# A change to a kernel

A Trainium2 kernel in raw Bass. Each change is traced through the code before it is run; then its result is given, and at the end why.

## The inputs

From the reference program:

~~~python
kernel_name = 'mk_cond_resid_d1_seqx_r4_55f2ae'
~~~

The reference program's inputs, by name, type and shape:

~~~text
x: float32 [128, 64, 256]
cond_256: float32 [128, 64]
L0_cond_Wq: float32 [256, 256]
L0_cond_Wk: float32 [256, 256]
L0_cond_Wv: float32 [256, 256]
L0_cond_Wo: float32 [256, 256]
L0_cond_g1w: float32 [256, 64]
L0_cond_g1b: float32 [256]
L0_cond_b1w: float32 [256, 64]
L0_cond_b1b: float32 [256]
L0_cond_g2w: float32 [256, 64]
L0_cond_g2b: float32 [256]
L0_cond_b2w: float32 [256, 64]
L0_cond_b2b: float32 [256]
L0_cond_gate_w: float32 [1024, 256]
L0_cond_hid_w: float32 [1024, 256]
L0_cond_out_w: float32 [256, 1024]
~~~

## The kernel

This version passes the check below. Parts that the changes do not touch are left out, as marked.

~~~python
from contextlib import ExitStack
import concourse.bass as bass
from concourse import mybir
ALU = mybir.AluOpType
ACT = mybir.ActivationFunctionType
AX_X = mybir.AxisListType.X
F32 = mybir.dt.float32
F32R = mybir.dt.float32r
P = 128
B, L, D = 128, 64, 256
DT = 64
HEADS, DH = 16, 16
HID = 4 * D
EPS = 1e-6
SEQS = 8
TOK = SEQS * L
TILES = B // SEQS
BLK = TOK // P
CH = D // P
PAIRS = HEADS // 2
ROWS = 2 * DH
CHUNKS = HID // P
TOGETHER = P // ROWS
# ... lines 24 to 26 left out
GATE, HIDDEN, Y, PAIR = 0, 1, 2, 4
def conditioned_block(nc, x, xT, condT, modT, attW, gateT, hidT, outT, consts, out):
    x_t = x.rearrange("(t k s) l c -> t (s l) k c", k=BLK, s=P // L)
    out_t = out.rearrange("(t k s) l c -> t (s l) k c", k=BLK, s=P // L)
    with ExitStack() as ctx:
        def sb(name, shape, dt=F32):
            return ctx.enter_context(nc.sbuf_tensor(name, shape, dt))
        def sem(name):
            return ctx.enter_context(nc.semaphore(name))
        ps = ctx.enter_context(nc.psum_tensor("ps", [P, 8, 512], F32))
# ... lines 37 to 55 left out
        minus_half = sb("minus_half", [P, BLK])
        x_in = sb("x_in", [P, BLK, D])
        ms1 = sb("ms1", [P, BLK])
        mse1 = sb("mse1", [P, BLK])
# ... lines 60 to 67 stand in the diff
        queries = sb("queries", [P, CH, TOK])
        keys = sb("keys", [P, CH, SEQS, 2, L])
        values = sb("values", [P, SEQS, PAIRS, ROWS])
        row_max = sb("row_max", [P, TOGETHER, SEQS])
# ... lines 72 to 89 left out
        h_hi = sb("h_hi", [P, KEPT, TOK], F32R)
        h_lo = sb("h_lo", [P, KEPT, TOK], F32R)
        consts_in, mod_in, att_w_in, gate_w_in, hid_w_in, out_w_in = map(
            sem, ["consts_in", "mod_in", "att_w_in", "gate_w_in", "hid_w_in", "out_w_in"])
# ... lines 94 to 100 stand in the diff
        q_mm, q_act_done, q_dve_done, k_mm, k_act_done, k_dve_done, v_mm, v_act_done, v_dve_done = map(
            sem, ["q_mm", "q_act_done", "q_dve_done", "k_mm", "k_act_done", "k_dve_done", "v_mm", "v_act_done",
                  "v_dve_done"])
        score_mm, max_done, shift_done, exp_done, summed, recip_done, divided, probsT_mm, probsT_done = map(
            sem, ["score_mm", "max_done", "shift_done", "exp_done", "summed", "recip_done", "divided", "probsT_mm",
                  "probsT_done"])
        pv_mm, zeros_set = sem("pv_mm"), sem("zeros_set")
        attT_hi_done, attT_lo_done, proj_mm, x1_done, sum_done = map(
            sem, ["attT_hi_done", "attT_lo_done", "proj_mm", "x1_done", "sum_done"])
        ms2_done, mse2_done, inv2_done, scaled2, scaled2_rest = map(
            sem, ["ms2_done", "mse2_done", "inv2_done", "scaled2", "scaled2_rest"])
        xT2_done, gained2, xn2_first, xn2_second, xn2_hi_done, xn2_lo_first, xn2_lo_second = map(
            sem, ["xT2_done", "gained2", "xn2_first", "xn2_second", "xn2_hi_done", "xn2_lo_first", "xn2_lo_second"])
        gate_mm, hid_mm, tanh_done, silu_done, h_done, h_hi_done, h_lo_done, down_mm, result_done = map(
            sem, ["gate_mm", "hid_mm", "tanh_done", "silu_done", "h_done", "h_hi_done", "h_lo_done",
                  "down_mm", "result_done"])
        def wait(eng, semaphore, count):
            if not isinstance(count, int) or count > 0:
                eng.wait_ge(semaphore, count)
# ... lines 120 to 127 left out
        def alone(t):
            return isinstance(t, int) and t == 0
        def bank_of(t, p):
            return GATE + p % TOGETHER if alone(t) and p >= TOGETHER else PAIR + p % TOGETHER
        def q_bank(u, c):
            return HIDDEN if alone(u) else PAIR + 3 * c
        def k_bank(u, c):
            return (GATE, Y)[c] if alone(u) else PAIR + 1 - c
        def v_bank(u, half):
            return Y + half if alone(u) else PAIR + half
        def att_bank(t, r):
            return PAIR + 2 if r else PAIR if alone(t) else HIDDEN
        def values_of(u, seq, head):
            return ps[seq * L:(seq + 1) * L, v_bank(u, 0):v_bank(u, 0) + 2, :].rearrange(
                "p a (k n h d) -> p (a k) n h d", k=2, h=2, d=DH)[:, :, :, head, :]
        def value_rows(seq, head):
# ... lines 144 to 147 left out
        def _(sp):
            sp.dma_start(x_in[:, :, :], x_t[0]).then_inc(x_loaded, 16)
            sp.dma_start(xT_in[:, :, :], xT[0]).then_inc(xT_loaded, 16)
            sp.dma_start(mod_w, modT).then_inc(mod_in, 16)
# ... lines 152 to 160 left out
            def iteration(t, attend, mlp, finish, ahead):
                if ahead:
                    sp.wait_ge(scaled1, t + 1)
                    sp.dma_start(xT_in[:, :, :], xT[t + 1]).then_inc(xT_loaded, 16)
                if finish and (attend or mlp):
                    sp.wait_ge(result_done, 2 * (t - 1))
                    sp.dma_start(out_t[t - 2], result[:, :, :]).then_inc(stored, 16)
                if finish and not (attend or mlp):
                    for half in range(2):
                        blocks = slice(2 * half, 2 * half + 2)
                        sp.wait_ge(result_done, 2 * (t - 1) - 1 + half)
                        sp.dma_start(out_t[t - 2, :, blocks, :], result[:, blocks, :]).then_inc(stored, 16)
                if ahead:
# ... lines 174 to 185 stand in the diff
        def _(pool):
            pool.memset(eps[:, :], EPS).then_inc(powers_set, 1)
            pool.memset(minus_half[:, :], -0.5).then_inc(powers_set, 1)
            pool.memset(values[:, :, :, :], 0.0).then_inc(zeros_set, 1)
            pool.wait_ge(powers_set, 2)
            def inverse_rms(u, ms, ms_done, mse, mse_done, inv, inv_done, read, count):
# ... lines 192 to 194 left out
                wait(pool, read, count)
                nc.gpsimd.tensor_tensor(inv[:, :], mse[:, :], minus_half[:, :], ALU.pow).then_inc(inv_done, 1)
            def low_norm1(u, c):
                pool.wait_ge(xn1_hi_done, CH * u + c + 1)
                wait(pool, v_mm, 2 * u)
                nc.gpsimd.tensor_tensor(xn1_lo[:, c, :], xn1[:, c, :], xn1_hi[:, c, :].bitcast(F32),
                                        ALU.subtract).then_inc(xn1_lo_done, 1)
            def low_norm2(u):
                pool.wait_ge(xn2_hi_done, CH * u + 1)
                wait(pool, hid_mm, CHUNKS * u)
                nc.gpsimd.tensor_tensor(xn2_lo[:, 0, :], xn2[:, 0, :], xn2_hi[:, 0, :].bitcast(F32),
                                        ALU.subtract).then_inc(xn2_lo_first, 1)
            def low_hidden(u, j):
                pool.wait_ge(h_hi_done, CHUNKS * u + j + 1)
                wait(pool, down_mm, CHUNKS * u + j - KEPT + 1)
                nc.gpsimd.tensor_tensor(h_lo[:, j % KEPT, :], h[:, j % 2, :], h_hi[:, j % KEPT, :].bitcast(F32),
                                        ALU.subtract).then_inc(h_lo_done, 1)
            def divide(t, p):
                pool.wait_ge(recip_done, PAIRS * t + p + 1)
# ... lines 214 to 220 stand in the diff
            pool.wait_ge(scaled1, 1)
            for part in range(2):
# ... lines 223 to 231 left out
                            hid_w_hi[:, :, :].rearrange("p c n -> p (c n)"), 0)
            def low_out_weights():
# ... lines 234 to 240 stand in the diff
            def sum_of_inputs(u):
                pool.wait_ge(x1_done, 2 * u + 2)
                wait(pool, result_done, 2 * u)
                nc.gpsimd.tensor_tensor(x_plus_x1[:, :, :], x1[:, :, :], x_res[:, :, :], ALU.add).then_inc(sum_done, 1)
            def first_tile(t, ahead):
# ... lines 246 to 315 stand in the diff
                low_hidden(u, 6)
                low_hidden(u, 7)
            def iteration(t, attend, mlp, finish, ahead):
# ... lines 319 to 330 left out
        def _(act):
# ... lines 332 to 357 left out
            def second_norm2(u):
                wait(act, xn2_lo_second, u)
                second_norm(u, 2, ps[:, HIDDEN, :], (xT2_done, CH * u + CH), xn2, xn2_second)
            def squares1(u):
                mean_squares(u, x_in, x_loaded, (16 * u + 16, 16 * u + 16), squares, (inv1_done, u), ms1, ms1_done)
            def squares2(u):
                mean_squares(u, x1, x1_done, (2 * u + 1, 2 * u + 2), x_scaled2, (xT2_done, CH * u), ms2, ms2_done)
# ... lines 365 to 368 left out
            def high_norm2(u, c):
                act.wait_ge((xn2_first, xn2_second)[c], u + 1)
                wait(act, hid_mm, CHUNKS * u)
                nc.scalar.copy(xn2_hi[:, c, :], xn2[:, c, :]).then_inc(xn2_hi_done, 1)
# ... lines 373 to 379 left out
            def first_queries(u):
                act.wait_ge(q_mm, CH * u + 1)
                nc.scalar.copy(queries[:, 0, :], ps[:, q_bank(u, 0), :]).then_inc(q_act_done, 1)
# ... lines 383 to 390 left out
            def tanh(u, j):
                act.wait_ge(gate_mm, CHUNKS * u + j + 1)
                wait(act, h_done, CHUNKS * u + j)
                nc.scalar.activation(act_g[:, :], ps[:, GATE, :], ACT.Tanh, scale=0.5).then_inc(tanh_done, 1)
            def high_hidden(u, j):
                act.wait_ge(h_done, CHUNKS * u + j + 1)
                wait(act, down_mm, CHUNKS * u + j - KEPT + 1)
                nc.scalar.copy(h_hi[:, j % KEPT, :], h[:, j % 2, :]).then_inc(h_hi_done, 1)
            def exp(t, p):
                act.wait_ge(shift_done, PAIRS * t + p + 1)
                own = probs[:, p % TOGETHER, :]
                nc.scalar.activation(own, own, ACT.Exp).then_inc(exp_done, 1)
            def keep_transposed(t, p):
                act.wait_ge(probsT_mm, PAIRS * t + p + 1)
                wait(act, pv_mm, ROUNDS * t + p // TOGETHER)
                nc.scalar.copy(probsT[:, p % TOGETHER, :], ps[:, bank_of(t, p), :]).then_inc(probsT_done, 1)
            def high_attention(t, r):
                act.wait_ge(pv_mm, ROUNDS * t + r + 1)
                wait(act, proj_mm, 2 * t)
                nc.scalar.copy(attT_hi[:, r, :], ps[:, att_bank(t, r), :]).then_inc(attT_hi_done, 1)
# ... lines 411 to 423 left out
            def high_hid_weights():
                high_weights(2, hid_w_in, 16, hid_w_hi[:, :, :].rearrange("p c n -> p (c n)"), 0)
            def high_out_weights():
                high_weights(3, out_w_in, 16, out_w_hi[:, :, :].rearrange("p j n -> p (j n)"), 1)
            def scale_second(t):
                act.wait_ge(inv2_done, t + 1)
                act.wait_ge(ms2_done, t + 1)
                for k in range(BLK // 2):
                    last = nc.scalar.activation(x_scaled2[:, k, :], x1[:, k, :], ACT.Copy, scale=inv2[:, k:k + 1])
                last.then_inc(scaled2, 1)
            def keep_input(t):
                wait(act, sum_done, t)
                act.wait_ge(x_loaded, 16 * t + 16)
# ... lines 437 to 476 stand in the diff
                exp(t, 0)
# ... lines 478 to 574 stand in the diff
                tanh(u, 4)
                high_hidden(u, 4)
                tanh(u, 5)
# ... lines 578 to 582 left out
            def iteration(t, attend, mlp, finish, ahead):
# ... lines 584 to 591 left out
                else:
                    last_tile(t, finish, ahead)
            over_tiles(act, iteration)
        @block.vector
# ... lines 596 to 607 stand in the diff
            def scale_second_rest(t):
                dve.wait_ge(inv2_done, t + 1)
                for k in range(BLK // 2, BLK):
                    last = nc.vector.tensor_scalar(x_scaled2[:, k, :], x1[:, k, :], inv2[:, k:k + 1], None, ALU.mult)
                last.then_inc(scaled2_rest, 1)
# ... lines 613 to 623 left out
            def first_norm1(u):
                gain(u, 0, xn1[:, 0, :], (scaled1, u + 1), xn1, gained1)
                add_shift(u, 1, xn1, gained1, xn1_first)
            def first_norm2(u):
                wait(dve, xn2_lo_first, u)
                gain(u, 2, ps[:, GATE, :], (xT2_done, CH * u + 1), xn2, gained2)
                add_shift(u, 3, xn2, gained2, xn2_first)
            def low_norm2(u):
                dve.wait_ge(xn2_hi_done, CH * u + 2)
                wait(dve, hid_mm, CHUNKS * u)
                nc.vector.tensor_tensor(xn2_lo[:, 1, :], xn2[:, 1, :], xn2_hi[:, 1, :].bitcast(F32),
                                        ALU.subtract).then_inc(xn2_lo_second, 1)
            def second_keys(u):
                dve.wait_ge(k_mm, CH * u + 2)
                for head in range(2):
                    last = nc.vector.tensor_scalar(
# ... lines 640 to 642 left out
            def second_queries(u):
                dve.wait_ge(q_mm, CH * u + 2)
                nc.vector.tensor_copy(queries[:, 1, :], ps[:, q_bank(u, 1), :]).then_inc(q_dve_done, 1)
            def second_values(u):
                dve.wait_ge(v_mm, 2 * u + 2)
                wait(dve, pv_mm, ROUNDS * u)
                if alone(u):
                    dve.wait_ge(zeros_set, 1)
                for head in range(2):
                    last = nc.vector.tensor_copy(value_rows(1, head), values_of(u, 1, head))
# ... lines 653 to 658 stand in the diff
            def shift(t, p):
                dve.wait_ge(max_done, PAIRS * t + p + 1)
                wait(dve, probsT_mm, PAIRS * t + p - TOGETHER + 1)
                nc.vector.tensor_tensor(probs[:, p % TOGETHER, :].rearrange("p (b k) -> p b k", k=L),
                                        ps[:, bank_of(t, p), :].rearrange("p (b k) -> p b k", k=L),
                                        row_max[:, p % TOGETHER, :].unsqueeze(2).to_broadcast([P, SEQS, L]),
                                        ALU.subtract).then_inc(shift_done, 1)
            def reciprocals(t, p):
                dve.wait_ge(exp_done, PAIRS * t + p + 1)
# ... lines 668 to 673 left out
            def low_attention(t, r):
# ... lines 675 to 678 left out
            def silu(u, j):
                dve.wait_ge(tanh_done, CHUNKS * u + j + 1)
                nc.vector.scalar_tensor_tensor(act_g[:, :], act_g[:, :], 1.0, ps[:, GATE, :],
                                               ALU.add, ALU.mult).then_inc(silu_done, 1)
# ... lines 683 to 722 left out
            def first_residual(t):
                wait(dve, sum_done, t)
                wait(dve, ms2_done, t)
# ... lines 726 to 728 left out
                for half in range(2):
                    dve.wait_ge(proj_mm, 2 * t + half + 1)
                    nc.vector.tensor_tensor(x1[:, 2 * half:2 * half + 2, :],
                                            ps[:, PAIR + 2 + half, :].rearrange("p (k n) -> p k n", k=2),
# ... lines 733 to 884 stand in the diff
                hidden(u, 2)
                silu(u, 3)
                hidden(u, 3)
# ... lines 888 to 908 left out
        def _(pe):
            def three_passes(dst, a_hi, a_lo, b_hi, b_lo, first, last, skip=False):
# ... lines 911 to 920 stand in the diff
                pe.wait_ge(scaled2, u + 1)
                pe.wait_ge(scaled2_rest, u + 1)
                pe.wait_ge(x1_done, 2 * u + 2)
                wait(pe, h_done, CHUNKS * u)
                if alone(u):
                    pe.wait_ge(probsT_done, TOGETHER + 2)
                for k in range(BLK):
                    last = nc.tensor.transpose(ps[:, GATE + c, k * P:(k + 1) * P],
                                               x_scaled2[:, k, c * P:(c + 1) * P], ident)
                last.then_inc(xT2_done, 1)
            def channel_major(m, c, dst):
# ... lines 932 to 935 left out
                for i in range(CH):
                    last = nc.tensor.matmul(dst, att_w_hi[:, m, i, w], xn1_lo[:, i, :], start=False, stop=i == CH - 1)
# ... lines 938 to 976 left out
            def scores(t, r):
# ... lines 978 to 993 left out
                for b in range(SEQS):
                    k, seq = divmod(b, 2)
                    for g in range(TOGETHER):
                        rows = slice(g * ROWS, g * ROWS + ROWS)
                        last = nc.tensor.matmul(ps[seq * L:(seq + 1) * L, bank_of(t, TOGETHER * r + g),
# ... lines 999 to 1002 left out
                last.then_inc(score_mm, 1)
            def transpose_probs(t, p):
                pe.wait_ge(divided, PAIRS * t + p + 1)
                for k in range(BLK):
# ... lines 1007 to 1013 stand in the diff
                        pe.wait_ge(v_act_done, 1)
# ... lines 1015 to 1020 stand in the diff
                        last = nc.tensor.matmul(ps[g * ROWS:(g + 1) * ROWS, att_bank(t, r), tok],
                                                values[:, b, TOGETHER * r + g, :], probsT[:, g, tok],
                                                start=True, stop=True)
                last.then_inc(pv_mm, 1)
            def gate(u, j):
                wait(pe, silu_done, CHUNKS * u + j)
# ... lines 1027 to 1037 left out
                for i in range(CH):
                    last = nc.tensor.matmul(ps[:, GATE, :], gate_w_hi[:, i, w], xn2_lo[:, i, :], start=False,
# ... lines 1040 to 1053 left out
            def down(u, j):
# ... lines 1055 to 1057 left out
                for k in range(BLK):
                    tok = slice(k * P, (k + 1) * P)
                    last = three_passes(ps[:, Y + k // 2, (k % 2) * D:(k % 2) * D + D],
# ... lines 1061 to 1063 left out
                last.then_inc(down_mm, 1)
            def gains_and_shifts(norm):
                for m in (2 * norm, 2 * norm + 1):
                    for c in range(CH):
                        at = ((m % 2) * CH + c) * B
                        nc.tensor.matmul(ps[:, Y + norm, at:at + B], mod_w[:, m, c * P:(c + 1) * P], cond_sb[:, :],
                                         start=True, stop=True).then_inc(mod_mm, 1)
# ... lines 1071 to 1077 stand in the diff
            pe.wait_ge(w_split, 1)
            project_k(0, 0)
            project_q(0, 0)
            def project_out(t, ahead):
                pe.wait_ge(attT_lo_done, ROUNDS * t + ROUNDS)
                if ahead:
                    pe.wait_ge(q_dve_done, t + 2)
                for k in range(BLK):
                    tok = slice(k * P, (k + 1) * P)
                    for c in range(CH):
                        last = three_passes(ps[:, PAIR + 2 + k // 2, (k % 2) * D:(k % 2) * D + D],
                                            attT_hi[:, c, tok], attT_lo[:, c, tok],
                                            att_w_hi[:, 3, c, :], att_w_lo[:, 3, c, :], c == 0, c == CH - 1)
                    if k % 2:
                        last.then_inc(proj_mm, 1)
            def first_tile(t, ahead):
# ... lines 1094 to 1122 stand in the diff
                gate(u, 0)
                hid(u, 0)
                gate(u, 1)
                hid(u, 1)
                down(u, 0)
                gate(u, 2)
                hid(u, 2)
                transpose_probs(t, 0)
# ... lines 1131 to 1167 stand in the diff
                u = t - 1
                scores(t, 0)
                gate(u, 0)
# ... lines 1171 to 1209 stand in the diff
                gate(u, 0)
# ... lines 1211 to 1234 stand in the diff
                if not mlp and attend:
                    first_tile(t, ahead)
# ... lines 1237 to 1272 left out
~~~

## The check

Each version is built for the chip and then run in the instruction-level simulator with its race detector on. The run must end, and the outputs must be finite and agree with the reference within bounds. A version can fail by a data race, a semaphore race, a deadlock, NaN or inf, wrong values, a read of memory that it has not written, or a refusal by the build. The simulator fills memory that was never written with NaN and refuses most reads of bytes that still belong to an earlier tile.

## Change 1, to the kernel above

~~~diff
--- before.py
+++ after.py
@@ -60,8 +60,6 @@
         inv1 = sb("inv1", [P, BLK])
         squares = sb("squares", [P, BLK, D])
         xT_in = sb("xT_in", [P, CH, TOK])
-        inv1_rows = nc.dram_tensor("inv1_rows", (BLK, P), F32, kind="Internal").ap()
-        inv1_all = sb("inv1_all", [P, TOK])
         xn1 = sb("xn1", [P, CH, TOK])
         xn1_hi = sb("xn1_hi", [P, CH, TOK], F32R)
         xn1_lo = sb("xn1_lo", [P, CH, TOK], F32R)
@@ -94,7 +92,7 @@
         w_hi_done, w_split = sem("w_hi_done"), sem("w_split")
         mod_mm, mod_done, table_loaded, powers_set = map(sem, ["mod_mm", "mod_done", "table_loaded", "powers_set"])
         x_loaded, xT_loaded, x_res_done, stored = sem("x_loaded"), sem("xT_loaded"), sem("x_res_done"), sem("stored")
-        inv1_out, inv1_in, inv1_mm = sem("inv1_out"), sem("inv1_in"), sem("inv1_mm")
+        inv1_mm = sem("inv1_mm")
         ms1_done, mse1_done, inv1_done, scaled1 = map(sem, ["ms1_done", "mse1_done", "inv1_done", "scaled1"])
         gained1, xn1_first, xn1_second, xn1_hi_done, xn1_lo_done = map(
             sem, ["gained1", "xn1_first", "xn1_second", "xn1_hi_done", "xn1_lo_done"])
@@ -174,12 +172,6 @@
                     sp.wait_ge(x_res_done, t + 1)
                     sp.wait_ge(ms1_done, t + 1)
                     sp.dma_start(x_in[:, :, :], x_t[t + 1]).then_inc(x_loaded, 16)
-                    sp.wait_ge(inv1_done, t + 2)
-                    sp.dma_start(inv1_rows.rearrange("k p -> p k"), inv1[:, :],
-                                 allow_slow_non_contiguous=True).then_inc(inv1_out, 16)
-                    sp.wait_ge(inv1_out, 16 * t + 16)
-                    sp.dma_start(inv1_all[:, :], inv1_rows.rearrange("k p -> (k p)").unsqueeze(0).to_broadcast([P, TOK])
-                                 ).then_inc(inv1_in, 16)
             over_tiles(sp, iteration)
             sp.wait_ge(stored, 16 * (TILES + 1))
         @block.gpsimd
@@ -214,7 +206,7 @@
                 own = probs[:, p % TOGETHER, :].rearrange("p (b k) -> p b k", k=L)
                 nc.gpsimd.tensor_tensor(own, own, recip[:, p % TOGETHER, :].unsqueeze(2).to_broadcast([P, SEQS, L]),
                                         ALU.mult).then_inc(divided, 1)
-            inverse_rms(0, ms1, ms1_done, mse1, mse1_done, inv1, inv1_done, scaled1, 0)
+            inverse_rms(0, ms1, ms1_done, mse1, mse1_done, inv1, inv1_done, inv1_mm, 0)
             def low_weights(n, lo, hi, piece):
                 pool.wait_ge(w_hi_done, n + 2)
                 nc.gpsimd.tensor_tensor(lo, raw[:, piece, :], hi.bitcast(F32), ALU.subtract).then_inc(w_split, 1)
@@ -234,7 +226,7 @@
                 low_weights(3, out_w_lo[:, :, :].rearrange("p j n -> p (j n)"),
                             out_w_hi[:, :, :].rearrange("p j n -> p (j n)"), 1)
             def next_inverse(t):
-                inverse_rms(t + 1, ms1, ms1_done, mse1, mse1_done, inv1, inv1_done, inv1_out, 16 * t)
+                inverse_rms(t + 1, ms1, ms1_done, mse1, mse1_done, inv1, inv1_done, inv1_mm, t + 1)
             def inverse2(t):
                 wait(pool, scaled2_rest, t)
                 inverse_rms(t, ms2, ms2_done, mse2, mse2_done, inv2, inv2_done, scaled2, t)
@@ -246,70 +238,70 @@
                 u = t - 1
                 divide(t, 0)
                 divide(t, 1)
-                next_inverse(t)
                 divide(t, 2)
                 divide(t, 3)
+                next_inverse(t)
                 divide(t, 4)
                 divide(t, 5)
-                low_norm1(t + 1, 0)
-                low_norm1(t + 1, 1)
                 divide(t, 6)
                 divide(t, 7)
                 low_hid_weights()
+                low_norm1(t + 1, 0)
+                low_norm1(t + 1, 1)
                 low_out_weights()
                 inverse2(t)
                 low_norm2(t)
             def steady_tile(t, finish, ahead):
                 u = t - 1
+                sum_of_inputs(u)
                 low_hidden(u, 0)
-                sum_of_inputs(u)
                 divide(t, 0)
+                divide(t, 1)
                 low_hidden(u, 1)
+                divide(t, 2)
+                divide(t, 3)
+                next_inverse(t)
+                low_hidden(u, 2)
+                low_hidden(u, 3)
+                divide(t, 4)
+                low_hidden(u, 4)
+                divide(t, 5)
+                divide(t, 6)
+                low_norm1(t + 1, 0)
+                low_norm1(t + 1, 1)
+                divide(t, 7)
+                low_hidden(u, 5)
+                low_hidden(u, 6)
+                inverse2(t)
+                low_hidden(u, 7)
+                low_norm2(t)
+            def last_tile(t, finish, ahead):
+                u = t - 1
+                divide(t, 0)
+                low_hidden(u, 0)
                 divide(t, 1)
                 divide(t, 2)
+                divide(t, 3)
+                low_hidden(u, 1)
+                sum_of_inputs(u)
                 low_hidden(u, 2)
-                divide(t, 3)
-                next_inverse(t)
+                divide(t, 4)
+                divide(t, 5)
                 low_hidden(u, 3)
                 low_hidden(u, 4)
-                low_norm1(t + 1, 0)
-                low_norm1(t + 1, 1)
-                divide(t, 4)
-                low_hidden(u, 5)
-                divide(t, 5)
-                low_hidden(u, 6)
                 divide(t, 6)
                 divide(t, 7)
+                low_hidden(u, 5)
+                inverse2(t)
+                low_hidden(u, 6)
                 low_hidden(u, 7)
-                inverse2(t)
-                low_norm2(t)
-            def last_tile(t, finish, ahead):
-                u = t - 1
-                low_hidden(u, 0)
-                sum_of_inputs(u)
-                divide(t, 0)
-                low_hidden(u, 1)
-                divide(t, 1)
-                divide(t, 2)
-                low_hidden(u, 2)
-                divide(t, 3)
-                low_hidden(u, 3)
-                low_hidden(u, 4)
-                divide(t, 4)
-                low_hidden(u, 5)
-                divide(t, 5)
-                low_hidden(u, 6)
-                divide(t, 6)
-                divide(t, 7)
-                low_hidden(u, 7)
-                inverse2(t)
                 low_norm2(t)
             def after_last(t, finish):
                 u = t - 1
                 low_hidden(u, 0)
-                sum_of_inputs(u)
                 low_hidden(u, 1)
                 low_hidden(u, 2)
+                sum_of_inputs(u)
                 low_hidden(u, 3)
                 low_hidden(u, 4)
                 low_hidden(u, 5)
@@ -437,40 +429,40 @@
                 nc.scalar.copy(x_res[:, :, :], x_in[:, :, :]).then_inc(x_res_done, 1)
             def first_tile(t, ahead):
                 u = t - 1
-                high_hid_weights()
-                keep_input(t)
                 exp(t, 0)
                 exp(t, 1)
-                squares1(t + 1)
+                first_values(0)
+                keep_input(t)
                 exp(t, 2)
-                first_values(0)
                 keep_transposed(t, 0)
                 exp(t, 3)
                 keep_transposed(t, 1)
+                squares1(t + 1)
                 keep_transposed(t, 2)
                 exp(t, 4)
                 keep_transposed(t, 3)
-                high_out_weights()
                 exp(t, 5)
+                high_hid_weights()
+                exp(t, 6)
                 high_attention(t, 0)
                 keep_transposed(t, 4)
+                keep_transposed(t, 5)
+                exp(t, 7)
+                high_out_weights()
+                keep_transposed(t, 6)
+                keep_transposed(t, 7)
                 second_norm1(t + 1)
                 high_norm1(t + 1, 0)
-                exp(t, 6)
+                high_attention(t, 1)
                 high_norm1(t + 1, 1)
-                keep_transposed(t, 5)
-                exp(t, 7)
+                first_keys(t + 1)
                 first_queries(t + 1)
-                first_keys(t + 1)
-                keep_transposed(t, 6)
-                keep_transposed(t, 7)
-                high_attention(t, 1)
                 squares2(t)
                 scale_second(t)
-                first_values(t + 1)
                 second_norm2(t)
                 high_norm2(t, 0)
                 high_norm2(t, 1)
+                first_values(t + 1)
             def steady_tile(t, finish, ahead):
                 u = t - 1
                 tanh(u, 0)
@@ -478,97 +470,97 @@
                 high_hidden(u, 0)
                 tanh(u, 1)
                 exp(t, 1)
+                keep_input(t)
+                exp(t, 2)
                 high_hidden(u, 1)
                 tanh(u, 2)
-                keep_input(t)
-                exp(t, 2)
+                exp(t, 3)
                 keep_transposed(t, 0)
                 keep_transposed(t, 1)
-                high_hidden(u, 2)
-                exp(t, 3)
                 tanh(u, 3)
                 squares1(t + 1)
-                high_hidden(u, 3)
+                high_hidden(u, 2)
                 keep_transposed(t, 2)
                 keep_transposed(t, 3)
                 tanh(u, 4)
+                high_hidden(u, 3)
                 high_hidden(u, 4)
+                exp(t, 4)
                 high_attention(t, 0)
-                exp(t, 4)
+                exp(t, 5)
                 tanh(u, 5)
-                exp(t, 5)
-                high_hidden(u, 5)
+                exp(t, 6)
                 second_norm1(t + 1)
-                tanh(u, 6)
                 high_norm1(t + 1, 0)
+                exp(t, 7)
                 high_norm1(t + 1, 1)
-                exp(t, 6)
-                exp(t, 7)
-                high_hidden(u, 6)
                 keep_transposed(t, 4)
                 keep_transposed(t, 5)
-                tanh(u, 7)
-                first_queries(t + 1)
-                first_keys(t + 1)
-                high_hidden(u, 7)
                 keep_transposed(t, 6)
                 keep_transposed(t, 7)
-                high_attention(t, 1)
-                squares2(t)
-                scale_second(t)
-                first_values(t + 1)
-                second_norm2(t)
-                high_norm2(t, 0)
-                high_norm2(t, 1)
-            def last_tile(t, finish, ahead):
-                u = t - 1
-                tanh(u, 0)
-                exp(t, 0)
-                high_hidden(u, 0)
-                tanh(u, 1)
-                exp(t, 1)
-                high_hidden(u, 1)
-                tanh(u, 2)
-                keep_input(t)
-                exp(t, 2)
-                keep_transposed(t, 0)
-                keep_transposed(t, 1)
-                high_hidden(u, 2)
-                exp(t, 3)
-                tanh(u, 3)
-                high_hidden(u, 3)
-                keep_transposed(t, 2)
-                keep_transposed(t, 3)
-                tanh(u, 4)
-                high_hidden(u, 4)
-                high_attention(t, 0)
-                exp(t, 4)
-                tanh(u, 5)
-                exp(t, 5)
                 high_hidden(u, 5)
                 tanh(u, 6)
-                exp(t, 6)
-                exp(t, 7)
+                first_keys(t + 1)
+                first_queries(t + 1)
+                high_attention(t, 1)
                 high_hidden(u, 6)
-                keep_transposed(t, 4)
-                keep_transposed(t, 5)
                 tanh(u, 7)
+                squares2(t)
                 high_hidden(u, 7)
-                keep_transposed(t, 6)
-                keep_transposed(t, 7)
-                high_attention(t, 1)
-                squares2(t)
                 scale_second(t)
                 second_norm2(t)
                 high_norm2(t, 0)
                 high_norm2(t, 1)
+                first_values(t + 1)
+            def last_tile(t, finish, ahead):
+                u = t - 1
+                tanh(u, 0)
+                exp(t, 0)
+                tanh(u, 1)
+                exp(t, 1)
+                high_hidden(u, 0)
+                tanh(u, 2)
+                exp(t, 2)
+                exp(t, 3)
+                high_hidden(u, 1)
+                tanh(u, 3)
+                keep_transposed(t, 0)
+                keep_transposed(t, 1)
+                keep_transposed(t, 2)
+                keep_transposed(t, 3)
+                high_hidden(u, 2)
+                tanh(u, 4)
+                exp(t, 4)
+                exp(t, 5)
+                high_attention(t, 0)
+                high_hidden(u, 3)
+                high_hidden(u, 4)
+                exp(t, 6)
+                tanh(u, 5)
+                exp(t, 7)
+                keep_transposed(t, 4)
+                keep_transposed(t, 5)
+                keep_transposed(t, 6)
+                keep_transposed(t, 7)
+                tanh(u, 6)
+                keep_input(t)
+                high_hidden(u, 5)
+                high_attention(t, 1)
+                tanh(u, 7)
+                squares2(t)
+                high_hidden(u, 6)
+                scale_second(t)
+                high_hidden(u, 7)
+                second_norm2(t)
+                high_norm2(t, 0)
+                high_norm2(t, 1)
             def after_last(t, finish):
                 u = t - 1
                 tanh(u, 0)
+                tanh(u, 1)
                 high_hidden(u, 0)
-                tanh(u, 1)
+                tanh(u, 2)
                 high_hidden(u, 1)
-                tanh(u, 2)
                 high_hidden(u, 2)
                 tanh(u, 3)
                 high_hidden(u, 3)
@@ -596,12 +588,8 @@
         def _(dve):
             def scale_rows(u):
                 dve.wait_ge(xT_loaded, 16 * u + 16)
-                if alone(u):
-                    dve.wait_ge(inv1_mm, 1)
-                    factors = ps[:, PAIR, :]
-                else:
-                    dve.wait_ge(inv1_in, 16 * u)
-                    factors = inv1_all[:, :]
+                dve.wait_ge(inv1_mm, u + 1)
+                factors = ps[:, PAIR if alone(u) else HIDDEN, :]
                 wait(dve, xn1_lo_done, CH * u)
                 nc.vector.tensor_tensor(xn1[:, :, :], xT_in[:, :, :], factors.unsqueeze(1).to_broadcast([P, CH, TOK]),
                                         ALU.mult).then_inc(scaled1, 1)
@@ -653,6 +641,7 @@
                 last.then_inc(v_dve_done, 1)
             def row_maxima(t, p):
                 dve.wait_ge(score_mm, ROUNDS * t + p // TOGETHER + 1)
+                wait(dve, shift_done, PAIRS * t + p - TOGETHER + 1)
                 nc.vector.tensor_reduce(row_max[:, p % TOGETHER, :],
                                         ps[:, bank_of(t, p), :].rearrange("p (b k) -> p b k", k=L),
                                         AX_X, ALU.max).then_inc(max_done, 1)
@@ -733,152 +722,152 @@
                                             x_res[:, 2 * half:2 * half + 2, :], ALU.add).then_inc(x1_done, 1)
             def first_tile(t, ahead):
                 u = t - 1
+                row_maxima(t, 0)
+                shift(t, 0)
                 second_keys(0)
+                row_maxima(t, 1)
+                shift(t, 1)
+                row_maxima(t, 2)
+                reciprocals(t, 0)
+                shift(t, 2)
+                row_maxima(t, 3)
+                shift(t, 3)
+                reciprocals(t, 1)
+                second_queries(0)
+                reciprocals(t, 2)
+                second_values(0)
+                reciprocals(t, 3)
+                row_maxima(t, 4)
+                shift(t, 4)
+                row_maxima(t, 5)
+                shift(t, 5)
+                row_maxima(t, 6)
+                reciprocals(t, 4)
+                shift(t, 6)
+                reciprocals(t, 5)
+                row_maxima(t, 7)
+                reciprocals(t, 6)
+                shift(t, 7)
+                reciprocals(t, 7)
+                scale_rows(t + 1)
+                low_attention(t, 0)
+                first_norm1(t + 1)
+                low_attention(t, 1)
+                second_queries(t + 1)
+                first_residual(t)
+                second_keys(t + 1)
+                scale_second_rest(t)
+                first_norm2(t)
+                second_values(t + 1)
+            def steady_tile(t, finish, ahead):
+                u = t - 1
+                low_norm2(u)
+                results(t - 2)
                 row_maxima(t, 0)
                 row_maxima(t, 1)
                 shift(t, 0)
+                silu(u, 0)
+                hidden(u, 0)
                 row_maxima(t, 2)
                 shift(t, 1)
-                second_queries(0)
+                row_maxima(t, 3)
                 shift(t, 2)
+                silu(u, 1)
                 reciprocals(t, 0)
-                row_maxima(t, 3)
-                reciprocals(t, 1)
-                second_values(0)
-                shift(t, 3)
-                reciprocals(t, 2)
-                reciprocals(t, 3)
-                scale_rows(t + 1)
-                row_maxima(t, 4)
-                row_maxima(t, 5)
-                shift(t, 4)
-                row_maxima(t, 6)
-                reciprocals(t, 4)
-                shift(t, 5)
-                reciprocals(t, 5)
-                low_attention(t, 0)
-                first_norm1(t + 1)
-                row_maxima(t, 7)
-                shift(t, 6)
-                shift(t, 7)
-                reciprocals(t, 6)
-                reciprocals(t, 7)
-                second_queries(t + 1)
-                low_attention(t, 1)
-                first_residual(t)
-                second_keys(t + 1)
-                second_values(t + 1)
-                scale_second_rest(t)
-                first_norm2(t)
-            def steady_tile(t, finish, ahead):
-                u = t - 1
-                low_norm2(u)
-                row_maxima(t, 0)
-                shift(t, 0)
-                row_maxima(t, 1)
-                silu(u, 0)
-                hidden(u, 0)
-                shift(t, 1)
-                reciprocals(t, 0)
-                results(t - 2)
-                silu(u, 1)
                 hidden(u, 1)
                 reciprocals(t, 1)
-                row_maxima(t, 2)
-                shift(t, 2)
-                row_maxima(t, 3)
+                shift(t, 3)
                 silu(u, 2)
+                reciprocals(t, 2)
                 hidden(u, 2)
-                shift(t, 3)
-                reciprocals(t, 2)
+                reciprocals(t, 3)
                 silu(u, 3)
-                reciprocals(t, 3)
                 hidden(u, 3)
                 silu(u, 4)
                 hidden(u, 4)
                 row_maxima(t, 4)
                 row_maxima(t, 5)
+                shift(t, 4)
+                row_maxima(t, 6)
+                shift(t, 5)
+                reciprocals(t, 4)
+                row_maxima(t, 7)
+                shift(t, 6)
                 low_attention(t, 0)
+                reciprocals(t, 5)
+                scale_rows(t + 1)
+                reciprocals(t, 6)
+                first_norm1(t + 1)
+                silu(u, 5)
+                shift(t, 7)
+                hidden(u, 5)
+                reciprocals(t, 7)
+                silu(u, 6)
+                low_attention(t, 1)
+                second_queries(t + 1)
+                hidden(u, 6)
+                silu(u, 7)
+                first_residual(t)
+                hidden(u, 7)
+                scale_second_rest(t)
+                second_keys(t + 1)
+                first_norm2(t)
+                second_values(t + 1)
+            def last_tile(t, finish, ahead):
+                u = t - 1
+                low_norm2(u)
+                row_maxima(t, 0)
+                row_maxima(t, 1)
+                shift(t, 0)
+                shift(t, 1)
+                silu(u, 0)
+                reciprocals(t, 0)
+                hidden(u, 0)
+                row_maxima(t, 2)
+                row_maxima(t, 3)
+                silu(u, 1)
+                reciprocals(t, 1)
+                hidden(u, 1)
+                shift(t, 2)
+                shift(t, 3)
+                silu(u, 2)
+                reciprocals(t, 2)
+                hidden(u, 2)
+                reciprocals(t, 3)
+                silu(u, 3)
+                results(t - 2)
+                hidden(u, 3)
+                silu(u, 4)
+                row_maxima(t, 4)
+                row_maxima(t, 5)
                 shift(t, 4)
-                scale_rows(t + 1)
-                silu(u, 5)
-                first_norm1(t + 1)
                 shift(t, 5)
-                hidden(u, 5)
+                row_maxima(t, 6)
                 reciprocals(t, 4)
-                row_maxima(t, 6)
-                silu(u, 6)
+                row_maxima(t, 7)
                 reciprocals(t, 5)
+                hidden(u, 4)
                 shift(t, 6)
-                row_maxima(t, 7)
-                hidden(u, 6)
+                low_attention(t, 0)
                 shift(t, 7)
                 reciprocals(t, 6)
+                silu(u, 5)
                 reciprocals(t, 7)
+                hidden(u, 5)
+                silu(u, 6)
+                low_attention(t, 1)
+                hidden(u, 6)
                 silu(u, 7)
+                first_residual(t)
                 hidden(u, 7)
-                low_attention(t, 1)
-                second_keys(t + 1)
-                second_queries(t + 1)
-                first_residual(t)
-                second_values(t + 1)
-                scale_second_rest(t)
-                first_norm2(t)
-            def last_tile(t, finish, ahead):
-                u = t - 1
-                low_norm2(u)
-                row_maxima(t, 0)
-                shift(t, 0)
-                row_maxima(t, 1)
-                silu(u, 0)
-                hidden(u, 0)
-                shift(t, 1)
-                reciprocals(t, 0)
-                results(t - 2)
-                silu(u, 1)
-                hidden(u, 1)
-                reciprocals(t, 1)
-                row_maxima(t, 2)
-                shift(t, 2)
-                row_maxima(t, 3)
-                silu(u, 2)
-                hidden(u, 2)
-                shift(t, 3)
-                reciprocals(t, 2)
-                silu(u, 3)
-                reciprocals(t, 3)
-                hidden(u, 3)
-                silu(u, 4)
-                hidden(u, 4)
-                row_maxima(t, 4)
-                row_maxima(t, 5)
-                low_attention(t, 0)
-                shift(t, 4)
-                silu(u, 5)
-                shift(t, 5)
-                hidden(u, 5)
-                reciprocals(t, 4)
-                row_maxima(t, 6)
-                silu(u, 6)
-                reciprocals(t, 5)
-                shift(t, 6)
-                row_maxima(t, 7)
-                hidden(u, 6)
-                shift(t, 7)
-                reciprocals(t, 6)
-                reciprocals(t, 7)
-                silu(u, 7)
-                hidden(u, 7)
-                low_attention(t, 1)
-                first_residual(t)
                 scale_second_rest(t)
                 first_norm2(t)
             def after_last(t, finish):
                 u = t - 1
                 low_norm2(u)
+                results(t - 2)
                 silu(u, 0)
                 hidden(u, 0)
-                results(t - 2)
                 silu(u, 1)
                 hidden(u, 1)
                 silu(u, 2)
@@ -911,10 +900,15 @@
                 nc.tensor.matmul(dst, a_hi, b_hi, start=first, stop=False, skip_group_check=skip)
                 nc.tensor.matmul(dst, a_hi, b_lo, start=False, stop=False, skip_group_check=skip)
                 return nc.tensor.matmul(dst, a_lo, b_hi, start=False, stop=last, skip_group_check=skip)
-            def spread_factors():
-                pe.wait_ge(inv1_done, 1)
+            def spread_factors(u):
+                pe.wait_ge(inv1_done, u + 1)
+                if not alone(u):
+                    wait(pe, h_done, CHUNKS * (u - 2) + 5)
+                if isinstance(u, int) and u == 1:
+                    pe.wait_ge(q_dve_done, 1)
+                    pe.wait_ge(mod_done, 2 * CH)
                 for k in range(BLK):
-                    last = nc.tensor.transpose(ps[:, PAIR, k * P:(k + 1) * P],
+                    last = nc.tensor.transpose(ps[:, PAIR if alone(u) else HIDDEN, k * P:(k + 1) * P],
                                                inv1[:, k:k + 1].to_broadcast([P, P]), ident)
                 last.then_inc(inv1_mm, 1)
             def transpose_norm2(u, c):
@@ -1007,7 +1001,7 @@
                     last = nc.tensor.transpose(ps[:, bank_of(t, p), k * P:(k + 1) * P],
                                                probs[:, p % TOGETHER, k * P:(k + 1) * P], ident)
                 last.then_inc(probsT_mm, 1)
-            def values_probs(t, r):
+            def values_probs(t, r, ahead=True):
                 pe.wait_ge(probsT_done, PAIRS * t + TOGETHER * (r + 1))
                 if r == 0:
                     if alone(t):
@@ -1015,6 +1009,8 @@
                         pe.wait_ge(v_dve_done, 1)
                     else:
                         pe.wait_ge(h_done, CHUNKS * (t - 1) + 5)
+                        if ahead:
+                            pe.wait_ge(scaled1, t + 2)
                 for b in range(SEQS):
                     tok = slice(b * L, (b + 1) * L)
                     for g in range(TOGETHER):
@@ -1071,7 +1067,7 @@
             pe.wait_ge(mod_in, 2 * 16)
             gains_and_shifts(0)
             pe.wait_ge(consts_in, 16)
-            spread_factors()
+            spread_factors(0)
             gains_and_shifts(1)
             pe.wait_ge(w_hi_done, 1)
             keep_clock_up(FILL_K, HIDDEN)
@@ -1094,29 +1090,30 @@
                 u = t - 1
                 project_k(0, 1)
                 scores(t, 0)
-                project_q(0, 1)
                 project_v(0, 1)
                 project_v(0, 0)
                 transpose_probs(t, 0)
+                project_q(0, 1)
+                transpose_probs(t, 1)
                 scores(t, 1)
-                transpose_probs(t, 1)
                 transpose_probs(t, 2)
                 transpose_probs(t, 3)
                 values_probs(t, 0)
+                spread_factors(t + 1)
                 transpose_probs(t, 4)
                 transpose_probs(t, 5)
-                project_q(t + 1, 0)
-                project_k(t + 1, 0)
                 transpose_probs(t, 6)
                 transpose_probs(t, 7)
                 values_probs(t, 1)
+                project_q(t + 1, 0)
+                project_q(t + 1, 1)
+                project_k(t + 1, 0)
+                project_out(t, ahead)
                 project_k(t + 1, 1)
-                project_q(t + 1, 1)
-                project_out(t, ahead)
                 project_v(t + 1, 1)
-                project_v(t + 1, 0)
                 transpose_norm2(t, 0)
                 transpose_norm2(t, 1)
+                project_v(t + 1, 0)
             def steady_tile(t, finish, ahead):
                 u = t - 1
                 scores(t, 0)
@@ -1131,37 +1128,38 @@
                 transpose_probs(t, 1)
                 gate(u, 3)
                 hid(u, 3)
-                down(u, 1)
                 transpose_probs(t, 2)
                 transpose_probs(t, 3)
                 gate(u, 4)
                 hid(u, 4)
-                down(u, 2)
+                spread_factors(t + 1)
                 scores(t, 1)
                 values_probs(t, 0)
                 gate(u, 5)
+                down(u, 1)
+                down(u, 2)
                 down(u, 3)
+                down(u, 4)
                 hid(u, 5)
+                transpose_probs(t, 4)
+                transpose_probs(t, 5)
+                transpose_probs(t, 6)
                 gate(u, 6)
                 hid(u, 6)
-                down(u, 4)
-                transpose_probs(t, 4)
-                transpose_probs(t, 5)
+                project_q(t + 1, 0)
+                transpose_probs(t, 7)
+                project_k(t + 1, 0)
+                values_probs(t, 1)
+                project_q(t + 1, 1)
                 gate(u, 7)
+                project_out(t, ahead)
                 hid(u, 7)
-                project_q(t + 1, 0)
-                project_k(t + 1, 0)
-                transpose_probs(t, 6)
-                transpose_probs(t, 7)
+                project_k(t + 1, 1)
                 down(u, 5)
-                values_probs(t, 1)
-                project_k(t + 1, 1)
-                project_q(t + 1, 1)
-                project_out(t, ahead)
                 project_v(t + 1, 1)
-                project_v(t + 1, 0)
                 transpose_norm2(t, 0)
                 transpose_norm2(t, 1)
+                project_v(t + 1, 0)
                 down(u, 6)
                 down(u, 7)
             def last_tile(t, finish, ahead):
@@ -1171,39 +1169,39 @@
                 hid(u, 0)
                 gate(u, 1)
                 hid(u, 1)
-                down(u, 0)
+                transpose_probs(t, 0)
                 gate(u, 2)
                 hid(u, 2)
-                transpose_probs(t, 0)
                 transpose_probs(t, 1)
                 gate(u, 3)
                 hid(u, 3)
-                down(u, 1)
                 transpose_probs(t, 2)
                 transpose_probs(t, 3)
                 gate(u, 4)
+                scores(t, 1)
                 hid(u, 4)
-                down(u, 2)
-                scores(t, 1)
-                values_probs(t, 0)
                 gate(u, 5)
-                down(u, 3)
+                values_probs(t, 0, False)
+                down(u, 0)
+                down(u, 1)
+                transpose_probs(t, 4)
+                transpose_probs(t, 5)
                 hid(u, 5)
                 gate(u, 6)
-                hid(u, 6)
-                down(u, 4)
-                transpose_probs(t, 4)
-                transpose_probs(t, 5)
-                gate(u, 7)
-                hid(u, 7)
                 transpose_probs(t, 6)
                 transpose_probs(t, 7)
-                down(u, 5)
+                hid(u, 6)
                 values_probs(t, 1)
+                gate(u, 7)
                 project_out(t, ahead)
-                down(u, 6)
+                down(u, 2)
+                hid(u, 7)
+                down(u, 3)
+                down(u, 4)
                 transpose_norm2(t, 0)
                 transpose_norm2(t, 1)
+                down(u, 5)
+                down(u, 6)
                 down(u, 7)
             def after_last(t, finish):
                 u = t - 1
@@ -1211,24 +1209,24 @@
                 hid(u, 0, False)
                 gate(u, 1)
                 hid(u, 1, False)
+                gate(u, 2)
                 down(u, 0)
-                gate(u, 2)
                 hid(u, 2, False)
-                down(u, 1)
                 gate(u, 3)
                 hid(u, 3, False)
-                down(u, 2)
+                down(u, 1)
                 gate(u, 4)
                 hid(u, 4, False)
-                down(u, 3)
+                down(u, 2)
                 gate(u, 5)
                 hid(u, 5, False)
-                down(u, 4)
                 gate(u, 6)
                 hid(u, 6, False)
-                down(u, 5)
+                down(u, 3)
                 gate(u, 7)
                 hid(u, 7, False)
+                down(u, 4)
+                down(u, 5)
                 down(u, 6)
                 down(u, 7)
             def iteration(t, attend, mlp, finish, ahead):
~~~

### Trace

1. The diff, hunk by hunk:
 - `inv1_rows`, `inv1_all`, `inv1_out`, `inv1_in` and their two SP DMAs go; `inv1_mm` stays.
 - `inverse_rms` for norm 1 now waits on `inv1_mm`, with counts 0 and t+1.
 - Pool, ACT, DVE and PE orders are rewritten for all four tile kinds.
 - `scale_rows(u)` waits `inv1_mm >= u+1` and reads `PAIR` (u=0) or `HIDDEN`.
 - `row_maxima` gains a wait on `shift_done`.
 - `spread_factors(u)` takes an index and writes `PAIR` or `HIDDEN` with new waits.
 - `values_probs` gains `ahead` and a wait on `scaled1 >= t+2`.

2. Removed names. The printed users of `inv1_in`, `inv1_out` and `inv1_all` were the SP DMAs, `scale_rows` and `next_inverse`, and all three are rewritten. `inv1` is overwritten by `next_inverse(t)` after `inv1_mm >= t+1`, which spread t supplies once it has read `inv1`. This closes on that count.

3. Is `row_max` reused too early? Slot p%4 is shared by p and p-4. `wait(dve, shift_done, PAIRS*t + p - TOGETHER + 1)` for t=0, p=4 asks for 1, which is `shift(0, 0)`, earlier on the same queue. For t=1, p=0 it asks for 5, also earlier. No hang comes from it, and the overwrite follows the read.

4. Does inverse 1 arrive in tile 0? Pool reaches `next_inverse(0)` after `divide(0, 3)` and needs `squares1(1)`. ACT runs `keep_input(0)` before `squares1(1)`, and SP then loads x for tile 1. `divide(0, 3)` needs exp 3, which ACT issues before `squares1(1)`. The visible counts can be met.

5. Which banks does tile 0 use? `GATE, HIDDEN, Y, PAIR = 0, 1, 2, 4`, with `TOGETHER` = 128/32 = 4 and `PAIRS` = 8. `bank_of(0, p)` is 4+p for p in 0..3 and `GATE + p % TOGETHER`, so 0..3, for p in 4..7. Pair 5 therefore lives in bank 1, which is `HIDDEN`. `scores(0, 1)` writes its scores there, `row_maxima(0, 5)` and `shift(0, 5)` read them on DVE, `transpose_probs(0, 5)` writes the bank again and `keep_transposed(0, 5)` reads it.

6. Does `spread_factors(1)` respect pair 5? PE order in `first_tile` is `scores(t, 1)`, transposes 1..3, `values_probs(t, 0)`, `spread_factors(t + 1)`, transposes 4, 5. The spread writes `ps[:, HIDDEN, ...]`, bank 1, all 512 columns. Its waits are:
 - `inv1_done >= 2`
 - `h_done`, count 8*(1-2)+5 = -3, so skipped
 - `q_dve_done >= 1`
 - `mod_done >= 4`
 None of these names a shift or a row maximum of pair 5.

7. Could an indirect chain order it? `values_probs(0, 0)` waits `probsT_done >= 4`, set by `keep_transposed(0, 3)`. ACT issues that after `exp(t, 4)`, which waits `shift_done >= 5`, that is `shift(0, 4)`. On DVE `row_maxima(0, 5)` and `shift(0, 5)` come after `shift(0, 4)`. `inv1_done >= 2` passes through `divide(0, 3)`, hence `reciprocals(0, 3)`, earlier still on DVE. `q_dve_done` 1 is `second_queries(0)`, also earlier. `v_dve_done` 1 is `second_values(0)`, likewise earlier. So PE may write bank 1 while DVE has yet to read pair 5's scores or is reading them. The Trainium skill on PSUM says a TensorE write and a VectorE read of one bank and quadrant must be kept apart by a semaphore; here nothing does so. In a likely timing the shift finishes before 64 attention matmuls do, but that is speed, not order.

8. What does `scale_rows(1)` then read? DVE runs it after `reciprocals(t, 7)`, which needs `exp(0, 7)`. ACT places `exp(t, 7)` after `keep_transposed(t, 5)`, which needs `transpose_probs(0, 5)` to have written bank 1. So on every schedule that gets there, bank 1 holds transposed probabilities of pair 5, not the factors, when tile 1 is scaled. Those are finite wrong factors as well, but later than the unordered write in step 7.

9. Steady tile, t=1: `spread_factors(2)` waits `h_done >= 8*0+5` = 5. `hidden(0, 4)` has then read bank 1, which frees it from the hidden products. The bank of pair 5 is now 4+1 = 5, so the collision of step 5 is confined to tile 0.

10. Does `values_probs(1, 0)` get its `scaled1 >= 3`? Only `scale_rows(2)` raises it to 3. DVE's steady order is `low_attention(t, 0)`, `reciprocals(t, 5)`, `scale_rows(t + 1)`. The body of `low_attention` is left out; `project_out` waits on `attT_lo_done` but not on `attT_hi_done` before using both `attT_hi` and `attT_lo`, so the low half has to follow the high half. `high_attention(t, 0)` waits `pv_mm >= ROUNDS*t + 1`, which `values_probs(t, 0)` itself sets. That gives a ring: PE waits for `scale_rows(2)`, which stands behind `low_attention(1, 0)`, which needs ACT, which needs PE. A deadlock in tile 1 looks very likely, resting on the one omitted wait.

11. The last tile passes `False` to `values_probs(t, 0, False)`, so no `scaled1` beyond the end is awaited, and it has no spread. That place is sound.

12. Weighing: the printed lines give a tile-0 overwrite of bank 1 with no order against DVE's reads of pair 5, wrong factors for tile 1, and a probable ring in tile 1. The unordered bank access is met first in time, before PE reaches the steady tile. The race detector should report it before the simulator can stall, with the deadlock the main alternative.

Verdict before the run: it fails with a data race (chance of passing: 3 in 100).

### Result

The version failed with a data race.

~~~text
PsumBankConflict: PSUM bank conflict (core 0): PE WRITE(ps) and the earlier DVE READ(ps) both use PSUM bank 1, partitions 0-31, and nothing orders them: the earlier instruction is DVE instruction #38 and engine PE is only synchronized with DVE instructions through #36.
Prior Instruction I-1400 : DVE TensorTensor wait:S[probsT_mm]>=2 out=[dt.float32@probs_set+512:[[2048, 128], [1, 512]]] in=[dt.float32@ps_set+512:[[4096, 128], [1, 512]], dt.float32@row_max_set+8:[[32, 128], [1, 8], [0, 64]]] op=AluOpType.subtract  update:S[shift_done]++1
Current Instruction I-2365 :  PE Matmult wait:S[mod_done]>=4 out=[dt.float32@ps_set+512:[[4096, 128], [1, 128]]] in=[dt.float32@consts_sb_set:[[138, 128], [1, 128]], dt.float32@inv1_set:[[4, 128], [0, 128]]] start_tensor_calc=True stop_tensor_calc=True is_transpose=True tile_size=(128, 128) tile_position=(0, 0) 
~~~

## Trying a fix

Steps 6 to 8 hold: PE's I-2365 is the spread into bank 1; DVE's I-1400, number 38, is pair 5's shift, beyond 36. Spread and scaling must follow `keep_transposed(0, 5)`. Step 10's ring needs `scale_rows(t + 1)` ahead of `low_attention(t, 0)`.

~~~diff
--- before.py
+++ after.py
@@ -786,4 +786,5 @@
                 silu(u, 4)
                 hidden(u, 4)
+                scale_rows(t + 1)
                 row_maxima(t, 4)
                 row_maxima(t, 5)
@@ -796,5 +797,4 @@
                 low_attention(t, 0)
                 reciprocals(t, 5)
-                scale_rows(t + 1)
                 reciprocals(t, 6)
                 first_norm1(t + 1)
@@ -908,4 +908,5 @@
                     pe.wait_ge(q_dve_done, 1)
                     pe.wait_ge(mod_done, 2 * CH)
+                    pe.wait_ge(probsT_done, TOGETHER + 2)
                 for k in range(BLK):
                     last = nc.tensor.transpose(ps[:, PAIR if alone(u) else HIDDEN, k * P:(k + 1) * P],
@@ -1100,9 +1101,9 @@
                 transpose_probs(t, 3)
                 values_probs(t, 0)
-                spread_factors(t + 1)
                 transpose_probs(t, 4)
                 transpose_probs(t, 5)
                 transpose_probs(t, 6)
                 transpose_probs(t, 7)
+                spread_factors(t + 1)
                 values_probs(t, 1)
                 project_q(t + 1, 0)
~~~

`probsT_done >= 6` puts the spread of tile 1 after every use of bank 1 by pair 5, and `scale_rows(1)` then reads factors. In steady tiles the scaling needs only `hidden(u, 4)` and the spread, both ahead of the attention matmuls, so the ring opens. The risk lies in the many other reordered calls, whose left-out waits may no longer cover a bank or buffer, or may close another ring. The visible counts form none. Chance of passing: 77 in 100.

The patched version passed the check.

The run confirms that both moves and the wait pass together; no hunk ran alone, nor did the patched version on a chip. The patch cures the unordered write. It gives up tile 0's spread ahead of transposes 4 to 7. Whether the steady scaling could stand as late as directly before `low_attention(t, 0)` rests on the left-out value of `KEPT`: `reciprocals(t, 4)` needs `exp(t, 4)`, which follows `high_hidden(u, 4)` and its wait on `down_mm`. "Steps 6 to 8 hold" is too wide: `transpose_probs(t, 1)` precedes `scores(t, 1)`, and a round has 32 matmuls. "needs only" omits `xT_loaded` and `xn1_lo_done`.

## Why change 1 failed

Deciding rule, from the message and the Trainium skill's PSUM page: two engines on one bank and quadrant need a semaphore order. The kernel before change 1 spread only tile 0, into `PAIR`; later factors went through DRAM.

A chip would be exposed too: that page records an error and wrong data when such accesses overlap.

The trace in hindsight. Steps 5 to 7 decided it, by the cause the message names.

Step 6 misplaces one PE call: after the change `transpose_probs(t, 1)` stands before `scores(t, 1)`, and only transposes 2 and 3 lie between those scores and `values_probs(t, 0)`. The argument does not rest on that.

Step 7 is false in "64 attention matmuls": one `values_probs` round issues 8*4 = 32. Its "likely timing" was a guess too; the ordering argument needs neither.

Step 8's overwrite holds by the printed lines (not run); the patched version removes it by spreading after pair 5's last use of bank 1; the scaling of tile 1 keeps its place.

Step 9's "frees it" relies on the left-out body of `hidden`. Step 10 relies on the left-out body of `low_attention`. Its ring was never run; the patched version moves `scale_rows(t + 1)` ahead of `low_attention(t, 0)` in the steady tile and so lacks it. The ring is likely real.

To carry over. When a PE write is moved into a PSUM bank that has other uses, list every other engine's earlier reads and writes of that bank under each tile's mapping, a special first tile included, and find the wait that reaches past the last one on each engine.
